# Starting each layer's first two adjacency tiles on the tensor engine before the last row block of the split features is ready

A Trainium2 kernel in raw Bass, reviewed for correctness before it was run.

## The reference

~~~python
import numpy as np
import jax
import jax.numpy as jnp
def _softmax(x, axis=-1):
    return jax.nn.softmax(x, axis=axis)
def _gelu(x):
    return jax.nn.gelu(x, approximate=True)
def _silu(x):
    return jax.nn.silu(x)
def _sigmoid(x):
    return jax.nn.sigmoid(x)
def _layernorm(x, axis=-1, eps=1e-05):
    m = jnp.mean(x, axis=axis, keepdims=True)
    v = jnp.var(x, axis=axis, keepdims=True)
    return (x - m) / jnp.sqrt(v + eps)
def _scatter_add(tgt, idx, src, axis=0):
    return tgt.at[idx].add(src)
def _segment_sum(src, seg, n):
    return jax.ops.segment_sum(src, seg, n)
kernel_name = 'mk_gnn_preln_d4_gnn_r8_a6dd3f'
def setup_inputs(seed: int=0):
    np.random.seed(seed)
    _w = jnp.asarray
    def _rec_inputs():
        import jax
        import jax.numpy as jnp
        _gk = jax.random.key(seed)
        x = -0.0008691 + 1 * jax.random.normal(jax.random.fold_in(_gk, 1), (6250, 64), jnp.float32)
        src = jax.random.randint(jax.random.fold_in(_gk, 2), (200000,), 0, 6250, jnp.int32)
        dst = jnp.minimum((6250 * jax.random.uniform(jax.random.fold_in(_gk, 3), (200000,)) ** 2.0).astype(jnp.int32), 49999)
        _o = jnp.argsort(dst, stable=True)
        src = src[_o]
        dst = dst[_o]
        edge_attr_16 = 5.96457e-05 + 0.999887 * jax.random.normal(jax.random.fold_in(_gk, 12), (200000, 16), jnp.float32)
        edge_attr_32 = 0.000102155 + 1.00015 * jax.random.normal(jax.random.fold_in(_gk, 13), (200000, 32), jnp.float32)
        return (x, src, dst, edge_attr_16, edge_attr_32)
    x, src, dst, edge_attr_16, edge_attr_32 = _rec_inputs()
    def _L0_gnn_setup():
        import jax, jax.numpy as jnp
        import numpy as np
        N_NODES = 2500
        N_EDGES = 80000
        H = 64
        E_FEAT = 16
        T = 2
        def _gru_cell(a, h, W_ih, W_hh, b_ih, b_hh):
            gi = a @ W_ih.T + b_ih
            gh = h @ W_hh.T + b_hh
            i_r, i_z, i_n = jnp.split(gi, 3, axis=1)
            h_r, h_z, h_n = jnp.split(gh, 3, axis=1)
            r = jax.nn.sigmoid(i_r + h_r)
            z = jax.nn.sigmoid(i_z + h_z)
            n = jnp.tanh(i_n + r * h_n)
            return (1.0 - z) * n + z * h
        key = jax.random.key(seed)
        ks = jax.random.split(key, 10)
        hv = jax.random.normal(ks[0], (N_NODES, H), dtype=jnp.float32)
        e = jax.random.normal(ks[1], (N_EDGES, E_FEAT), dtype=jnp.float32)
        src = jax.random.randint(ks[2], (N_EDGES,), 0, N_NODES, dtype=jnp.int32)
        dst = jax.random.randint(ks[3], (N_EDGES,), 0, N_NODES, dtype=jnp.int32)
        s = 0.1
        W_msg = jax.random.normal(ks[4], (T, 2 * H + E_FEAT, 2 * H), dtype=jnp.float32) * s
        b_msg = jax.random.normal(ks[5], (T, 2 * H), dtype=jnp.float32) * s
        W_ih = jax.random.normal(ks[6], (T, 3 * H, 2 * H), dtype=jnp.float32) * s
        W_hh = jax.random.normal(ks[7], (T, 3 * H, H), dtype=jnp.float32) * s
        b_ih = jax.random.normal(ks[8], (T, 3 * H), dtype=jnp.float32) * s
        b_hh = jax.random.normal(ks[9], (T, 3 * H), dtype=jnp.float32) * s
        return {'hv': hv, 'e': e, 'src': src, 'dst': dst, 'W_msg': W_msg, 'b_msg': b_msg, 'W_ih': W_ih, 'W_hh': W_hh, 'b_ih': b_ih, 'b_hh': b_hh}
    _L0_gnn_all = _L0_gnn_setup()
    _L0_gnn_in = {k: v for k, v in _L0_gnn_all.items() if k in ('W_msg', 'b_msg', 'W_ih', 'W_hh', 'b_ih', 'b_hh')}
    del _L0_gnn_all
    def _L1_gnn_setup():
        import jax, jax.numpy as jnp
        import numpy as np
        N_NODES = 12500
        def gcn_conv(x, src, dst, W, b, n_nodes):
            h = x @ W
            deg = jax.ops.segment_sum(jnp.ones_like(src, dtype=x.dtype), dst, num_segments=n_nodes)
            dinv = jax.lax.rsqrt(deg)
            norm = dinv[src] * dinv[dst]
            msgs = h[src] * norm[:, None]
            out = jax.ops.segment_sum(msgs, dst, num_segments=n_nodes)
            return out + b
        key = jax.random.key(seed)
        k1, k2, k3, k4 = jax.random.split(key, 4)
        in_dim, hid_dim, out_dim = (64, 128, 64)
        n_edges = 200000
        x = jax.random.normal(k1, (N_NODES, in_dim), dtype=jnp.float32)
        edge_index = jax.random.randint(k2, (2, n_edges), 0, N_NODES, dtype=jnp.int64)
        W1 = jax.random.normal(k3, (in_dim, hid_dim), dtype=jnp.float32) * (1.0 / np.sqrt(in_dim))
        W2 = jax.random.normal(k4, (hid_dim, out_dim), dtype=jnp.float32) * (1.0 / np.sqrt(hid_dim))
        b1 = jnp.zeros((hid_dim,), dtype=jnp.float32)
        b2 = jnp.zeros((out_dim,), dtype=jnp.float32)
        return {'x': x, 'edge_index': edge_index, 'W1': W1, 'b1': b1, 'W2': W2, 'b2': b2}
    _L1_gnn_all = _L1_gnn_setup()
    _L1_gnn_in = {k: v for k, v in _L1_gnn_all.items() if k in ('W1', 'b1', 'W2', 'b2')}
    del _L1_gnn_all
    def _L2_gnn_setup():
        import jax, jax.numpy as jnp
        import numpy as np
        N_NODES = 12500
        N_EDGES = 200000
        IN_CH = 64
        OUT_CH = 64
        EDGE_DIM = 16
        key = jax.random.key(seed)
        ks = jax.random.split(key, 8)
        x = jax.random.normal(ks[0], (N_NODES, IN_CH), dtype=jnp.float32)
        edge_index = jax.random.randint(ks[1], (2, N_EDGES), 0, N_NODES, dtype=jnp.int64)
        edge_attr = jax.random.normal(ks[2], (N_EDGES, EDGE_DIM), dtype=jnp.float32)
        W_l = jax.random.normal(ks[3], (IN_CH, OUT_CH), dtype=jnp.float32) / np.sqrt(IN_CH)
        b_l = jnp.zeros((OUT_CH,), dtype=jnp.float32)
        W_r = jax.random.normal(ks[4], (IN_CH, OUT_CH), dtype=jnp.float32) / np.sqrt(IN_CH)
        W_e = jax.random.normal(ks[5], (EDGE_DIM, OUT_CH), dtype=jnp.float32) / np.sqrt(EDGE_DIM)
        b_e = jax.random.normal(ks[6], (OUT_CH,), dtype=jnp.float32) * 0.01
        return {'x': x, 'edge_index': edge_index, 'edge_attr': edge_attr, 'W_l': W_l, 'b_l': b_l, 'W_r': W_r, 'W_e': W_e, 'b_e': b_e}
    _L2_gnn_all = _L2_gnn_setup()
    _L2_gnn_in = {k: v for k, v in _L2_gnn_all.items() if k in ('W_l', 'b_l', 'W_r', 'W_e', 'b_e')}
    del _L2_gnn_all
    def _L3_gnn_setup():
        import jax, jax.numpy as jnp
        import numpy as np
        N_NODES = 12500
        N_EDGES = 125000
        NODE_DIM = 64
        EDGE_DIM = 32
        HIDDEN = 64
        def _unif(key, shape, fan_in):
            bound = 1.0 / np.sqrt(fan_in)
            return jax.random.uniform(key, shape, jnp.float32, -bound, bound)
        key = jax.random.key(seed)
        ks = jax.random.split(key, 11)
        node_features = jax.random.normal(ks[0], (N_NODES, NODE_DIM), jnp.float32)
        edge_index = jax.random.randint(ks[1], (2, N_EDGES), 0, N_NODES, dtype=jnp.int64)
        edge_features = jax.random.normal(ks[2], (N_EDGES, EDGE_DIM), jnp.float32)
        in_dim = 2 * NODE_DIM + EDGE_DIM
        W1 = _unif(ks[3], (HIDDEN, in_dim), in_dim)
        b1 = _unif(ks[4], (HIDDEN,), in_dim)
        W2 = _unif(ks[5], (HIDDEN, HIDDEN), HIDDEN)
        b2 = _unif(ks[6], (HIDDEN,), HIDDEN)
        w_ih = _unif(ks[7], (3 * NODE_DIM, HIDDEN), NODE_DIM)
        w_hh = _unif(ks[8], (3 * NODE_DIM, NODE_DIM), NODE_DIM)
        b_ih = _unif(ks[9], (3 * NODE_DIM,), NODE_DIM)
        b_hh = _unif(ks[10], (3 * NODE_DIM,), NODE_DIM)
        return {'node_features': node_features, 'edge_index': edge_index, 'edge_features': edge_features, 'W1': W1, 'b1': b1, 'W2': W2, 'b2': b2, 'w_ih': w_ih, 'w_hh': w_hh, 'b_ih': b_ih, 'b_hh': b_hh}
    _L3_gnn_all = _L3_gnn_setup()
    _L3_gnn_in = {k: v for k, v in _L3_gnn_all.items() if k in ('W1', 'b1', 'W2', 'b2', 'w_ih', 'w_hh', 'b_ih', 'b_hh')}
    del _L3_gnn_all
    return {'x': x, 'src': src, 'dst': dst, 'edge_attr_16': edge_attr_16, 'edge_attr_32': edge_attr_32, 'L0_gnn_W_msg': _L0_gnn_in['W_msg'], 'L0_gnn_b_msg': _L0_gnn_in['b_msg'], 'L0_gnn_W_ih': _L0_gnn_in['W_ih'], 'L0_gnn_W_hh': _L0_gnn_in['W_hh'], 'L0_gnn_b_ih': _L0_gnn_in['b_ih'], 'L0_gnn_b_hh': _L0_gnn_in['b_hh'], 'L1_gnn_W1': _L1_gnn_in['W1'], 'L1_gnn_b1': _L1_gnn_in['b1'], 'L1_gnn_W2': _L1_gnn_in['W2'], 'L1_gnn_b2': _L1_gnn_in['b2'], 'L2_gnn_W_l': _L2_gnn_in['W_l'], 'L2_gnn_b_l': _L2_gnn_in['b_l'], 'L2_gnn_W_r': _L2_gnn_in['W_r'], 'L2_gnn_W_e': _L2_gnn_in['W_e'], 'L2_gnn_b_e': _L2_gnn_in['b_e'], 'L3_gnn_W1': _L3_gnn_in['W1'], 'L3_gnn_b1': _L3_gnn_in['b1'], 'L3_gnn_W2': _L3_gnn_in['W2'], 'L3_gnn_b2': _L3_gnn_in['b2'], 'L3_gnn_w_ih': _L3_gnn_in['w_ih'], 'L3_gnn_w_hh': _L3_gnn_in['w_hh'], 'L3_gnn_b_ih': _L3_gnn_in['b_ih'], 'L3_gnn_b_hh': _L3_gnn_in['b_hh']}
def reference(x, src, dst, edge_attr_16, edge_attr_32, L0_gnn_W_msg, L0_gnn_b_msg, L0_gnn_W_ih, L0_gnn_W_hh, L0_gnn_b_ih, L0_gnn_b_hh, L1_gnn_W1, L1_gnn_b1, L1_gnn_W2, L1_gnn_b2, L2_gnn_W_l, L2_gnn_b_l, L2_gnn_W_r, L2_gnn_W_e, L2_gnn_b_e, L3_gnn_W1, L3_gnn_b1, L3_gnn_W2, L3_gnn_b2, L3_gnn_w_ih, L3_gnn_w_hh, L3_gnn_b_ih, L3_gnn_b_hh):
    import jax
    import jax.numpy as jnp
    def _L0_gnn_ref(hv, e, src, dst, W_msg, b_msg, W_ih, W_hh, b_ih, b_hh):
        import jax, jax.numpy as jnp
        import numpy as np
        N_NODES = 2500
        N_EDGES = 80000
        H = 64
        E_FEAT = 16
        T = 2
        def _gru_cell(a, h, W_ih, W_hh, b_ih, b_hh):
            gi = a @ W_ih.T + b_ih
            gh = h @ W_hh.T + b_hh
            i_r, i_z, i_n = jnp.split(gi, 3, axis=1)
            h_r, h_z, h_n = jnp.split(gh, 3, axis=1)
            r = jax.nn.sigmoid(i_r + h_r)
            z = jax.nn.sigmoid(i_z + h_z)
            n = jnp.tanh(i_n + r * h_n)
            return (1.0 - z) * n + z * h
        num_nodes = hv.shape[0]
        num_rounds = W_msg.shape[0]
        for t in range(num_rounds):
            msg_in = jnp.concatenate([hv[dst], hv[src], e], axis=1)
            msgs = msg_in @ W_msg[t] + b_msg[t]
            a = jax.ops.segment_sum(msgs, dst, num_segments=num_nodes)
            hv = _gru_cell(a, hv, W_ih[t], W_hh[t], b_ih[t], b_hh[t])
        return hv
    def _L1_gnn_ref(x, edge_index, W1, b1, W2, b2):
        import jax, jax.numpy as jnp
        import numpy as np
        N_NODES = 12500
        def gcn_conv(x, src, dst, W, b, n_nodes):
            h = x @ W
            deg = jax.ops.segment_sum(jnp.ones_like(src, dtype=x.dtype), dst, num_segments=n_nodes)
            dinv = jax.lax.rsqrt(deg)
            norm = dinv[src] * dinv[dst]
            msgs = h[src] * norm[:, None]
            out = jax.ops.segment_sum(msgs, dst, num_segments=n_nodes)
            return out + b
        n = x.shape[0]
        loops = jnp.arange(n, dtype=edge_index.dtype)
        src = jnp.concatenate([edge_index[0], loops])
        dst = jnp.concatenate([edge_index[1], loops])
        h = gcn_conv(x, src, dst, W1, b1, n)
        h = jax.nn.relu(h)
        out = gcn_conv(h, src, dst, W2, b2, n)
        return out
    def _L2_gnn_ref(x, edge_index, edge_attr, W_l, b_l, W_r, W_e, b_e):
        import jax, jax.numpy as jnp
        import numpy as np
        N_NODES = 12500
        N_EDGES = 200000
        IN_CH = 64
        OUT_CH = 64
        EDGE_DIM = 16
        N = x.shape[0]
        row, col = (edge_index[0], edge_index[1])
        x_j = x[row]
        agg = jax.ops.segment_sum(x_j, col, num_segments=N)
        cnt = jax.ops.segment_sum(jnp.ones((row.shape[0],), x.dtype), col, num_segments=N)
        mean = agg / jnp.maximum(cnt, 1.0)[:, None]
        out = mean @ W_l + b_l + x @ W_r
        e = edge_attr @ W_e + b_e
        out = out + jnp.zeros_like(out).at[col].set(e)
        return out
    def _L3_gnn_ref(node_features, edge_index, edge_features, W1, b1, W2, b2, w_ih, w_hh, b_ih, b_hh):
        import jax, jax.numpy as jnp
        import numpy as np
        N_NODES = 12500
        N_EDGES = 125000
        NODE_DIM = 64
        EDGE_DIM = 32
        HIDDEN = 64
        def _unif(key, shape, fan_in):
            bound = 1.0 / np.sqrt(fan_in)
            return jax.random.uniform(key, shape, jnp.float32, -bound, bound)
        src, dst = (edge_index[0], edge_index[1])
        x = jnp.concatenate([node_features[src], node_features[dst], edge_features], axis=-1)
        h = jax.nn.relu(x @ W1.T + b1)
        messages = h @ W2.T + b2
        agg = jax.ops.segment_sum(messages, dst, num_segments=node_features.shape[0])
        gi = agg @ w_ih.T + b_ih
        gh = node_features @ w_hh.T + b_hh
        i_r, i_z, i_n = jnp.split(gi, 3, axis=-1)
        h_r, h_z, h_n = jnp.split(gh, 3, axis=-1)
        r = jax.nn.sigmoid(i_r + h_r)
        z = jax.nn.sigmoid(i_z + h_z)
        n = jnp.tanh(i_n + r * h_n)
        return (1.0 - z) * n + z * node_features
    edge_index = jnp.stack([src, dst])
    h = jnp.maximum(_layernorm(x, axis=-1), 0.0)
    x = x + _L0_gnn_ref(h, edge_attr_16, src, dst, L0_gnn_W_msg, L0_gnn_b_msg, L0_gnn_W_ih, L0_gnn_W_hh, L0_gnn_b_ih, L0_gnn_b_hh)
    h = jnp.maximum(_layernorm(x, axis=-1), 0.0)
    x = x + _L1_gnn_ref(h, edge_index, L1_gnn_W1, L1_gnn_b1, L1_gnn_W2, L1_gnn_b2)
    h = jnp.maximum(_layernorm(x, axis=-1), 0.0)
    x = x + _L2_gnn_ref(h, edge_index, edge_attr_16, L2_gnn_W_l, L2_gnn_b_l, L2_gnn_W_r, L2_gnn_W_e, L2_gnn_b_e)
    h = jnp.maximum(_layernorm(x, axis=-1), 0.0)
    x = x + _L3_gnn_ref(h, edge_index, edge_attr_32, L3_gnn_W1, L3_gnn_b1, L3_gnn_W2, L3_gnn_b2, L3_gnn_w_ih, L3_gnn_w_hh, L3_gnn_b_ih, L3_gnn_b_hh)
    return x
_drawn_inputs = setup_inputs
def setup_inputs(seed=0):
    import zlib
    import numpy as np
    out = dict(_drawn_inputs(seed))
    spreads = {'L1_gnn_b1': (0.0, 0.1), 'L1_gnn_b2': (0.0, 0.1), 'L2_gnn_b_l': (0.0, 0.1)}
    factors = {'L0_gnn_b_ih': 2.859,
     'L0_gnn_b_hh': 2.758,
     'L2_gnn_b_e': 8.0,
     'L3_gnn_b_ih': 5.555,
     'L3_gnn_b_hh': 7.973}
    for name, (base, spread) in spreads.items():
        noise = np.random.default_rng([zlib.crc32(name.encode()), seed]).standard_normal(out[name].shape)
        drawn = base * np.exp(spread * noise) if base else spread * noise
        out[name] = jnp.asarray(drawn.astype(out[name].dtype))
    for name, factor in factors.items():
        out[name] = (out[name] * factor).astype(out[name].dtype)
    return out
~~~

## The kernel before

This version passed the check below.

Parts that the change does not touch are left out, as marked.

~~~python
import concourse.bass as bass
from concourse import mybir
from contextlib import ExitStack
P = 128
N = 6250
E = 200000
H = 64
F16, F32 = 16, 32
NT = -(-N // P)
TB = 4
NB = -(-NT // TB)
NTP = NB * TB
CH = -(-E // P)
CHE = CH + 12
CHP = 13 * P
PAD_DST = 8191
GC = 6
TH = 3
GMAX = (CH + GC) * 171 >> 10
NG = -(-CH // GC)
RING = 8
AHEAD = 4
DEEP = 4
PAD_C = NG * GC
NV = NG - 1 + NT
VW = 316
SLOT = 64
VB = VW // 4 - 1
GL = NG + 3
FAR = 4096.0
SC = 6
SMAX = -(-(CH + 1) // (2 * SC))
RAW = 2 * 2 * SC
RBG = 4
RBLK = RBG * RAW
RBMAX = -(-SMAX // RBG)
EPS = 1e-5
DW = 8
WT = P // DW
NW = NT * WT
WL = 16
WK = 7
WP = NW // WK
WC = NT * DW
GW = 3
GF = 4
GS = GF + 2
NTQ = (NT + 3) // 4
CHB = CH + 5
DENSE = 4
ONES_F = 0x42600000
SHIFTED_F = 0x42000000
GWMAX = -(-(CH + GW) // GW)
TC = NT * P
E16W = F16 + 1
HX = H + 2 + E16W
SCALE = 8.0
BIG_BITS = 0x40404040
# ... lines 59 to 65 left out
ALU = mybir.AluOpType
ACT = mybir.ActivationFunctionType
AX = mybir.AxisListType.X
ds = bass.ds
def gnn(nc, D, out):
    with ExitStack() as ctx:
        def sb(name, shape, dt=f32):
            return ctx.enter_context(nc.sbuf_tensor(name, shape, dt))
        def ps(name, shape):
            return ctx.enter_context(nc.psum_tensor(name, shape, f32))
        def sem(name):
            return ctx.enter_context(nc.semaphore(name))
# ... lines 78 to 86 left out
        amat_w = [part(TC // 4) for _ in range(4)]
        amat = [a.bitcast(f8).rearrange("p (s d) -> p s d", d=P) for a in amat_w]
        pair = part3(NTP, 2 * H)
        auxT_w = part(NTP * P)
# ... lines 91 to 127 left out
        W = {k: sb("sb_" + k, list(a.shape)) for k, a in D.items() if k[0] == "w"}
        scr = sb("scr", [P, 3 * CHP])
        hsp = [a.bitcast(bf16).rearrange("p (t f) -> p t f", f=3 * H) for a in (scr[:, 0:NT * 3 * H // 2], hsp_odd)]
        cidx_i = scr[:, 0:CHP].bitcast(i32)
        cidx = scr[:, 2 * CHP:3 * CHP]
# ... lines 133 to 137 left out
        VR = 4
# ... lines 139 to 178 left out
        HI = GW * WC // 4
# ... lines 180 to 237 left out
        qblk = gath_w[:, 0:TB * H].rearrange("p (n f) -> p n f", f=H)
        qsp = hsp[1]
        hstage = late_part3(TB, HX)
        hT = late_part(TB * P)[0:HX, :]
        uT_odd = aT
        hT_odd = late[0:HX, 0:TB * P]
        rz = late_part3(TB, 2 * H)
        rest0 = late_part3(TB, H)
        rest1 = late_part3(TB, H)
        ps_all = ps("ps_all", [P, 8, 512])
        ps_front = ps_all[:, 0:3, :]
        ps_back = ps_all[:, 3:6, :]
        ps_flat = ps_all[:, :, :].rearrange("p b c -> p (b c)")
        ps_sums = ps_flat[:, 0:NT * SLOT].rearrange("p (t c) -> p t c", c=SLOT)[:, :, 0:3 * E16W]
        ps_zz = ps_front[:, 0:2, :]
        ps_t = ps_front[:, 2, :]
        ps_a = ps_back[:, 0, :]
        ps_m = ps_back[:, 1, :]
        ps_acc = ps_back[:, 2, :]
        ps_z = [ps_zz[:, 0, :], ps_zz[:, 1, :]]
        ps_g_odd = ps_zz[:, :, :].rearrange("p b (c f) -> p (b c) f", f=256)
        ps_g = ps_all[:, 6:8, :].rearrange("p b (c f) -> p (b c) f", f=256)
        ps_d = ps_all[:, 6:8, :]
        ps_pq = ps_acc[:, :].rearrange("p (n f) -> p n f", f=2 * H)
        edge_z = [z[:, :, 0:2 * 3 * H].rearrange("p b (c k f) -> p b c k f", c=2, k=3) for z in (ps_front, ps_back)]
        bank_w = [ps_z[0], ps_z[1], ps_t, ps_a]
        bank_c = [ps_t, ps_a, ps_m]
        table = nc.dram_tensor("table", (NT * P, 3 * H), bf16).ap()
        ptable = nc.dram_tensor("ptable", (NT * P, H), f32).ap()
        a_dram = nc.dram_tensor("a_dram", (NT, P, TC // 4), f32).ap()
        low_dram = nc.dram_tensor("low_dram", (CHP * P,), bf16).ap()
        s_x = sem("s_x")
        s_load = sem("s_load")
        s_cst = sem("s_cst")
        s_cum = sem("s_cum")
        s_rel = sem("s_rel")
        s_mask = sem("s_mask")
        s_ones = sem("s_ones")
        s_cumd = sem("s_cumd")
        s_mm = sem("s_mm")
        s_dst = sem("s_dst")
        s_edge = sem("s_edge")
        s_zero = sem("s_zero")
        s_bnd = sem("s_bnd")
        s_bndf = sem("s_bndf")
        s_tab = sem("s_tab")
        s_wsem = sem("s_wsem")
        s_keys = sem("s_keys")
        s_woh = [sem(f"s_woh{i}") for i in range(GS)]
        s_win = sem("s_win")
        s_winf = [sem(f"s_winf{i}") for i in range(GF)]
        s_at = [sem("s_at0"), sem("s_at1")]
        s_ast = [sem("s_ast0"), sem("s_ast1")]
        s_atf = [sem("s_atf0"), sem("s_atf1")]
        s_build = sem("s_build")
        s_al = [sem(f"s_al{j}") for j in range(4)]
        s_alf = [sem(f"s_alf{j}") for j in range(4)]
        s_or = sem("s_or")
        s_d = sem("s_d")
        s_df = sem("s_df")
        s_sp1 = sem("s_sp1")
        s_sp2 = sem("s_sp2")
        s_hsp = sem("s_hsp")
        s_flag1 = sem("s_flag1")
        s_flag = sem("s_flag")
        s_v = sem("s_v")
        s_pool = sem("s_pool")
        s_sq = sem("s_sq")
        s_sqd = sem("s_sqd")
        s_oh = sem("s_oh")
        s_ohT = sem("s_ohT")
        s_seg = [sem(f"s_seg{b}") for b in range(TH)]
        s_e16 = sem("s_e16")
        s_e3 = sem("s_e3")
        s_e2 = sem("s_e2")
        s_st = sem("s_st")
        s_last = sem("s_last")
        s_lg = sem("s_lg")
        s_lgd = sem("s_lgd")
        s_hrdy = sem("s_hrdy")
        s_tw = sem("s_tw")
        s_twd = sem("s_twd")
        s_idx = sem("s_idx")
        s_g = [sem(f"s_g{j}") for j in range(GC)]
        s_gf = [sem(f"s_gf{b}") for b in range(TH)]
        s_acc = sem("s_acc")
        s_accf = sem("s_accf")
        s_et = [sem(f"s_et{q}") for q in range(DEEP)]
        s_db = [sem(f"s_db{q}") for q in range(DEEP)]
        s_sg = sem("s_sg")
        s_done = sem("s_done")
        s_vt = sem("s_vt")
        s_cols = sem("s_cols")
        s_ge = sem("s_ge")
        s_rows = sem("s_rows")
        s_dl = sem("s_dl")
        s_low = sem("s_low")
        s_lowd = sem("s_lowd")
        s_row = [sem(f"s_row{r}") for r in range(RING)]
        s_land = sem("s_land")
        s_free = sem("s_free")
        s_y = sem("s_y")
        s_z = sem("s_z")
        s_r1 = sem("s_r1")
        s_rl = sem("s_rl")
        s_auxT = sem("s_auxT")
        s_wc = sem("s_wc")
        s_wcd = sem("s_wcd")
        s_stg = sem("s_stg")
        s_tp = sem("s_tp")
        s_stgf = sem("s_stgf")
        s_uT = sem("s_uT")
        s_hT = sem("s_hT")
        s_a = sem("s_a")
        s_aT = sem("s_aT")
        s_gt = sem("s_gt")
        s_gtf = sem("s_gtf")
        s_rz = sem("s_rz")
        s_rzf = sem("s_rzf")
        s_cd = sem("s_cd")
        s_cdd = sem("s_cdd")
# ... lines 359 to 417 left out
        SPLIT = [(0, 13), (13, 26), (26, 39), (39, NT)]
        PT_B = 8
        PT_SPLIT = [(0, PT_B * TB), (PT_B * TB, NT)]
        block = ctx.enter_context(nc.Block())
        @block.sync
        def _(sp):
# ... lines 424 to 457 left out
            def write_table(k):
                sp.dma_start(table.rearrange("(t p) f -> p t f", p=P), hsp[k % 2][:, :, :]).then_inc(s_tw, 16)
                sp.wait_ge(s_tw, 16)
                sp.sem_inc(s_tw, -16)
# ... lines 462 to 509 left out
        def _(pool):
# ... lines 511 to 533 left out
            pool.memset(zrow_h[:, :], 0.0)
            pool.memset(ones_c[:, :], 1.0).then_inc(s_ones, 1)
            pool.memset(flag[:, :], 0)
            pool.memset(aux[:, :, :], 0.0).then_inc(s_zero, 1)
            pool.wait_ge(s_tab, 1)
            pool.sem_inc(s_tab, -1)
            pool.wait_ge(s_e16, 16)
            for n in range(NV):
                pool.wait_ge(s_e2, n + 1)
                pool.tensor_tensor(eparts[:, n % VR, 2, :, :], eparts[:, n % VR, 1, :, :], eparts_h[:, n % VR, 1, :, :],
                                   ALU.subtract).then_inc(s_e3, 1)
            pool.wait_ge(s_last, 1)
            pool.sem_inc(s_last, -1)
            for t in range(NT):
                pool.indirect_dma_start(last_rows[:, t, :], None, D["e16"],
                                        bass.IndirectOffsetOnAxis(ap=last_i[:, t:t + 1], axis=0)).then_inc(s_lg, 16)
            pool.wait_ge(s_lg, 16 * NT)
            pool.sem_inc(s_lgd, 1)
            def spread():
                pool.wait_ge(s_twd, 1)
                pool.sem_inc(s_twd, -1)
                with pool.Fori(0, NT) as t:
                    lo, ng = load_range(pool, t)
                    with pool.Fori(0, ng) as g:
                        c = first_chunk(pool, lo, g)
                        for b in range(TH):
                            pool.wait_ge(s_gf[b], 1)
                            pool.sem_inc(s_gf[b], -1)
                            pool.tensor_copy(idx_st[:, 2 * b:2 * b + 2], src_i[:, ds(c + 2 * b, 2)]).then_inc(s_idx, 1)
                            pool.wait_ge(s_idx, 1)
                            pool.sem_inc(s_idx, -1)
                            for j in (2 * b, 2 * b + 1):
                                pool.indirect_dma_start(
                                    gath[:, j, :], None, table,
                                    bass.IndirectOffsetOnAxis(ap=idx_st[:, j:j + 1], axis=0)).then_inc(s_g[j], 16)
            pool.wait_ge(s_flag, 1)
            pool.sem_inc(s_flag, -1)
            big = pool.value_load(flag[0:1, 0:1], min_val=0, max_val=1)
            def after(ins):
                ins.then_inc(s_pool, 1)
                pool.wait_ge(s_pool, 1)
                pool.sem_inc(s_pool, -1)
            def split_block(parts, n):
                pool.wait_ge(s_hb, 1)
                pool.sem_inc(s_hb, -1)
                r0, r1 = rest0[:, 0:n, :], rest1[:, 0:n, :]
                after(pool.tensor_copy(r0, qblk[:, 0:n, :]))
                pool.sem_inc(s_qf, 1)
                after(pool.tensor_copy(parts[:, :, 0:H], r0))
                after(pool.tensor_tensor(r1, r0, parts[:, :, 0:H], ALU.subtract))
                after(pool.tensor_copy(parts[:, :, H:2 * H], r1))
                after(pool.tensor_tensor(r0, r1, parts[:, :, H:2 * H], ALU.subtract))
                after(pool.tensor_copy(parts[:, :, 2 * H:3 * H], r0))
            def split_blocks(k):
                to = hsp[(k + 1) % 2]
                with pool.Fori(0, NB - 1) as b:
                    split_block(to[:, ds(b * TB, TB), :], TB)
                t = (NB - 1) * TB
                split_block(to[:, t:NT, :], NT - t)
                pool.sem_inc(s_hsp, 1)
                if k < 4:
                    pool.sem_inc(s_hrdy, 1)
            for k in range(5):
                with pool.If(big):
                    spread()
                split_blocks(k)
            pool.wait_ge(s_twd, 1)
            pool.sem_inc(s_twd, -1)
            pool.sem_inc(s_free, RING)
            for g in range(NG):
                pool.wait_ge(s_free, 1)
                pool.sem_inc(s_free, -1)
                for j in range(GC):
                    pool.indirect_dma_start(
                        grow[:, g % RING, j, :], None, ptable,
                        bass.IndirectOffsetOnAxis(ap=src_i[:, g * GC + j:g * GC + j + 1], axis=0)).then_inc(s_row[g % RING], 16)
        @block.scalar
        def _(act):
            def norm():
                act.wait_ge(s_sq, 1)
                act.sem_inc(s_sq, -1)
                act.activation(pair[:, :, 0:H], pair[:, :, H:], ACT.Square).then_inc(s_sqd, 1)
                act.wait_ge(s_sq, 1)
                act.sem_inc(s_sq, -1)
                act.activation(rstd[:, :], rstd[:, :], ACT.Sqrt).then_inc(s_sqd, 1)
            def copy_uT(to=uT):
                act.wait_ge(s_tp, 1)
                act.sem_inc(s_tp, -1)
                act.sem_inc(s_stgf, 1)
                act.copy(to[:, :], ps_t[:, :]).then_inc(s_uT, 1)
            def copy_hT(to=hT):
                act.copy(to[:, :], ps_m[0:HX, :]).then_inc(s_hT, 1)
            def sigmoid(g):
                act.wait_ge(s_gt, 1)
                act.sem_inc(s_gt, -1)
                act.wait_ge(s_rzf, 1)
                act.sem_inc(s_rzf, -1)
                act.activation(rz[:, :, :], g[:, :, H:3 * H], ACT.Sigmoid).then_inc(s_rz, 1)
            def gates(g):
                sigmoid(g)
                tanh()
            def tanh():
                act.wait_ge(s_cd, 1)
                act.sem_inc(s_cd, -1)
                act.activation(cand[:, :, :], cand[:, :, :], ACT.Tanh).then_inc(s_th, 1)
            def gru():
                act.preload_act_table(ACT.Sigmoid)
                def turned(b):
                    copy_uT((uT, uT_odd)[b % 2])
                    copy_hT((hT, hT_odd)[b % 2])
                turned(0)
                turned(1)
                for b in range(NB):
                    sigmoid((ps_g, ps_g_odd)[b % 2])
                    if b + 2 < NB:
# ... lines 649 to 696 left out
            def build_tile(b):
                act.wait_ge(s_atf[b], 1)
                act.sem_inc(s_atf[b], -1)
                for w in range(WT):
                    act.wait_ge(s_win, 1)
                    act.sem_inc(s_win, -1)
                    act.sem_inc(s_woh[w % GF], 1)
                    act.activation(amat[b][:, :, w * DW:(w + 1) * DW],
                                   bank_w[w % GF][:, 0:WC].rearrange("p (s d) -> p s d", d=DW), ACT.Copy,
                                   scale=1.0 / SCALE, saturate=False).then_inc(s_winf[w % GF], 1)
# ... lines 707 to 722 left out
            norm()
            split(hsp[0], h, split_rest, SCALE)
            act.wait_ge(s_low, 1)
            act.sem_inc(s_low, -1)
# ... lines 727 to 785 left out
        def _(pe):
# ... lines 787 to 815 left out
                    for j in range(GC):
                        pe.matmul(z[:, j // 2, j % 2 * 3 * H:(j % 2 + 1) * 3 * H], onehotT[:, m, j * P:(j + 1) * P],
                                  qsp[:, ds(t, 1), :], start=j % 2 == 0, stop=False)
                    for b in range(TH):
                        last = pe.matmul(edge_z[m % 2][:, b, :, 0, :], e32t[:, m, b * P:(b + 1) * P],
                                         W["w_e3"][:, :].rearrange("p (c f) -> p c f", f=H), start=False, stop=True)
                    last.then_inc(s_z, 1)
                def seg(m):
                    pe.wait_ge(s_rl, 1)
                    pe.sem_inc(s_rl, -1)
                    for j in range(GC):
                        last = pe.matmul(ps_d[:, m % 2, 0:3 * H], masks[:, m, :, j], msg_h[:, m, j, :, :],
                                         start=j == 0, stop=j == GC - 1)
                    last.then_inc(s_sg, 1)
                def visit(n, m, t):
                    if n is None or n + 2 < NV:
                        new(t, (m + 2) % DEEP)
                    seg(m)
                new(0, 0)
                t1 = pe.value_load(visit_tab[0:1, 0:1, 2, 3:4].rearrange("o b w -> o (b w)"), min_val=0, max_val=NT - 1)
                new(t1, 1)
                all_visits(pe, 3, 4, visit)
            def front(u, hh):
                pe.wait_ge(s_stg, 1)
                pe.sem_inc(s_stg, -1)
                if u:
                    for j in range(TB):
                        last = pe.transpose(ps_t[:, j * P:(j + 1) * P], stage[:, j, :], ident[:, :])
                if hh:
                    for j in range(TB):
                        last = pe.transpose(ps_m[0:HX, j * P:(j + 1) * P], hstage[:, j, :], ident[:, :])
                last.then_inc(s_tp, 1)
            def turned():
                pe.wait_ge(s_uT, 1)
                pe.sem_inc(s_uT, -1)
                pe.wait_ge(s_hT, 1)
                pe.sem_inc(s_hT, -1)
            def gate_products(k, odd=False):
                g, u, hh = (ps_g_odd, uT_odd, hT_odd) if odd else (ps_g, uT, hT)
                for j in range(TB):
                    col = slice(j * P, (j + 1) * P)
                    pe.matmul(g[:, j, :], hh[:, col], W[f"w_h{k}"][:, :], start=True, stop=False)
                    last = pe.matmul(g[:, j, 0:3 * H], u[:, col], W[f"w_i{k}"][:, :], start=False, stop=True)
                last.then_inc(s_gt, 1)
            def gru(k):
                front(True, True)
                turned()
                front(True, True)
                for b in range(NB):
                    if b == NB - 1:
                        pe.wait_ge(s_cdd, 1)
                        pe.sem_inc(s_cdd, -1)
                    gate_products(k, b % 2 == 1)
                    if b + 1 < NB:
                        turned()
                    if b + 2 < NB:
                        front(True, True)
            def tile(k, b):
                pe.wait_ge(s_al[b], 16)
                pe.sem_inc(s_al[b], -16)
                pe.wait_ge(s_df, 1)
                pe.sem_inc(s_df, -1)
                for i in range(NT):
                    last = pe.matmul(ps_z[b % 2][:, 0:3 * H], amat[b][:, i, :], hsp[k % 2][:, i, :],
                                     start=(i == 0), stop=(i == NT - 1))
                last.then_inc(s_d, 1)
            def dense(k):
                with pe.Fori(0, NT // 4):
                    for b in range(4):
                        tile(k, b)
                tile(k, 0)
            def late_rows():
                pe.wait_ge(s_hst, 1)
                pe.sem_inc(s_hst, -1)
                for j in range(TB):
                    last = pe.transpose(ps_m[0:HX, j * P:(j + 1) * P], hstage[:, j, :], ident[:, :])
                last.then_inc(s_tp, 1)
            def late_products():
                pe.wait_ge(s_hT, 1)
                pe.sem_inc(s_hT, -1)
                pe.wait_ge(s_accf, 1)
                pe.sem_inc(s_accf, -1)
                for j in range(TB):
                    last = pe.matmul(ps_pq[:, j, :], hT[0:H + 2, j * P:(j + 1) * P], W["w_pq"][:, :], start=True, stop=True)
                last.then_inc(s_pq, 1)
            def layer(k, first=None, second=None, hh=None, pq=False):
                def turn():
                    front(True, hh is not None)
                def product(b):
                    pe.wait_ge(s_uT, 1)
                    pe.sem_inc(s_uT, -1)
                    first(b).then_inc(s_a, 1)
                def gates():
                    if hh is None:
                        pe.wait_ge(s_aT, 1)
                        pe.sem_inc(s_aT, -1)
                    else:
                        turned()
                    pe.wait_ge(s_gtf, 1)
                    pe.sem_inc(s_gtf, -1)
                    if hh is None:
                        for j in range(TB):
                            last = second(j, slice(j * P, (j + 1) * P))
                        last.then_inc(s_gt, 1)
                    else:
                        gate_products(hh)
                def block(b, late, tiles=(None, None, None)):
                    if tiles[0] is not None:
                        tile(k, tiles[0])
                    turn()
                    if tiles[1] is not None:
                        tile(k, tiles[1])
                    if hh is not None:
                        gates()
                    else:
                        product(b)
                    if late:
                        late_rows()
                    if tiles[2] is not None:
                        tile(k, tiles[2])
                    if late:
                        late_products()
                    if hh is None:
                        gates()
                pe.wait_ge(s_hsp, 1)
                pe.sem_inc(s_hsp, -1)
                with pe.If(big):
                    spread(k)
                    block(0, False)
                    with pe.Fori(1, NB) as b:
                        block(b, pq)
                with pe.Else():
                    for j in range(TB):
                        tile(k, j)
                    if pq:
                        block(0, False, (0, 1, 2))
                        tile(k, 3)
                    with pe.Fori(2 if pq else 1, NB - 1) as b:
                        block(b - 1, pq, (0, 1, 2))
                        tile(k, 3)
                    tile(k, 0)
                    block(NB - 2, pq)
                    block(NB - 1, pq)
                if pq:
                    late_rows()
                    late_products()
            def build_tile(t, dense=False):
                if True:
                    for k in range(WT):
                        if k == 0:
                            mores = load_runs(pe, more_tab[0:1, ds(t, 1), 0, :].rearrange("o t w -> o (t w)"),
                                              (GWMAX - 1,))
                        i, rest, more = k % GF, GF + k % 2, mores[k]
                        pe.wait_ge(s_winf[i], 1)
                        pe.sem_inc(s_winf[i], -1)
                        def product(u, j, **flags):
                            return pe.matmul(bank_w[i][:, 0:WC], oh_lo[u][:, j, :], oh_hi[u][:, j, :],
                                             **{"start": False, "stop": False, **flags})
                        pe.wait_ge(s_wsem, 1)
                        pe.sem_inc(s_wsem, -1)
                        product(i, 0, start=True)
                        for j in range(1, GW - 1):
                            product(i, j)
                        with pe.If(more):
                            with pe.Fori(0, more):
                                for u in (GF, GF + 1) if dense else (rest,):
                                    pe.wait_ge(s_wsem, 1)
                                    pe.sem_inc(s_wsem, -1)
                                    for j in range(GW):
                                        m = product(u, j)
                                    m.then_inc(s_woh[u], 1)
                        product(i, GW - 1, stop=True).then_inc(s_win, 1)
            pe.wait_ge(s_cst, 1)
            for k in range(13):
                pe.wait_ge(s_bnd, k + 1)
                for a in range(2):
                    for half in range(2):
                        m = pe.matmul(bank_w[2 * a + half][0:1, 0:NW // 2], vcol_h[:, 0:1],
                                      bounds[k % 8 * 2 + a][:, half * (NW // 2):(half + 1) * (NW // 2)],
                                      start=k == 0, stop=k == 12)
                m.then_inc(s_bndf, 1)
            pe.wait_ge(s_ones, 1)
            pe.sem_inc(s_ones, -1)
            pe.wait_ge(s_vt, 1)
            pe.sem_inc(s_vt, -1)
            for k in range(3):
                m = pe.matmul(ps_acc[:, k:k + 1], rowg[:, k, 0:P].rearrange("o p -> o p"), ones_c[0:1, 0:1], start=True, stop=True)
            m.then_inc(s_cols, 1)
            pe.wait_ge(s_ge, 1)
            pe.sem_inc(s_ge, -1)
            pe.matmul(ps_d[0:1, 0, 0:VW], vcol_h[:, 0:1], ge_visit, start=True, stop=True)
            pe.matmul(ps_d[0:1, 1, 0:VW], vcol_h[:, 1:2], ge_visit, start=True, stop=True)
            pe.matmul(ps_m[0:1, 0:GL], vcol_h[:, 1:2], ge_here[:, 0:GL], start=True, stop=True).then_inc(s_rows, 1)
            pe.wait_ge(s_tab, 1)
            pe.sem_inc(s_tab, -1)
            pe.wait_ge(s_e16, 16)
            def zero_sums(stop):
                for b in range(-(-NT * SLOT // 512)):
                    last = pe.matmul(ps_all[:, b, :], zrow_h[0:1, 0:P],
                                     zrow_h[0:1, 0:SLOT].unsqueeze(1).broadcast_to([1, 512 // SLOT, SLOT]),
                                     start=not stop, stop=stop)
                return last
            zero_sums(False)
            def feature_sums(n, t):
                to = ps_flat[:, ds(t * SLOT, 3 * E16W)].rearrange("p (k f) -> p k f", k=3)
                pe.wait_ge(s_mask, n + 1)
                pe.wait_ge(s_e3, n + 1)
                for j in range(SC):
                    last = pe.matmul(to, otile[:, n % VR, :, j], eparts_h[:, n % VR, :, j, :],
                                     start=False, stop=False)
                last.then_inc(s_st, 1)
            for n in range(NV):
                if n % 4 == 0:
                    tiles = visit_tiles(pe, n // 4)
                feature_sums(n, tiles[n % 4])
            zero_sums(True).then_inc(s_st, 1)
            pe.wait_ge(s_cum, 1)
            pe.sem_inc(s_cum, -1)
            pe.matmul(ps_acc[:, 0:NTP], later[:, :], deg[:, :], start=True, stop=False)
            pe.matmul(ps_acc[:, 0:NTP], ones_sq[:, :], rstd[:, :], start=False, stop=True).then_inc(s_cumd, 1)
            pe.wait_ge(s_load, 16 * n_load)
            for k in range(3):
                pe.matmul(bank_c[k][0:HX, 0:256], ident[0:HX, 0:HX], W[f"w_h{k}"][:, :], start=True, stop=False)
                pe.matmul(bank_c[k][0:HX, 0:3 * H], W[f"w_x{k}"][:, :], W[f"w_i{k}"][:, :], start=False, stop=True)
                pe.matmul(bank_c[k][:, 256:256 + 3 * H], W[f"w_a{k}"][:, :], W[f"w_i{k}"][:, :], start=True,
                          stop=True).then_inc(s_wc, 1)
            pe.wait_ge(s_wcd, 3)
            pe.sem_inc(s_wcd, -3)
            pe.wait_ge(s_build, 1)
            pe.sem_inc(s_build, -1)
            with pe.Fori(0, DENSE) as t:
                build_tile(t, True)
            with pe.Fori(DENSE, NT) as t:
                build_tile(t)
            pe.wait_ge(s_stg, 1)
            pe.sem_inc(s_stg, -1)
            for b in range(NB):
                if b >= 2:
                    pe.wait_ge(s_hT, 1)
                    pe.sem_inc(s_hT, -1)
                for j in range(TB):
                    last = pe.transpose((ps_m, ps_acc)[b % 2][0:H, j * P:(j + 1) * P], aux[:, b * TB + j, :], ident[:, :])
                last.then_inc(s_tp, 1)
            pe.wait_ge(s_hT, 2)
            pe.sem_inc(s_hT, -2)
            pe.sem_inc(s_auxT, 1)
            pe.wait_ge(s_hsp, 1)
            pe.sem_inc(s_hsp, -1)
            dense(0)
            pe.wait_ge(s_or, 1)
            pe.sem_inc(s_or, -1)
            pe.matmul(ps_m[0:1, 0:1], ones_c[:, :], lohi[:, 7:8], start=True, stop=True).then_inc(s_flag1, 1)
            pe.wait_ge(s_flag, 1)
            pe.sem_inc(s_flag, -1)
            big = pe.value_load(flag[0:1, 0:1], min_val=0, max_val=1)
            with pe.If(big):
                spread(0)
            gru(0)
            layer(1, hh=1)
            layer(2, lambda b: pe.matmul(ps_a[:, :], W["w_c1"][:, :], uT[:, :], start=True, stop=True),
                  lambda j, col: pe.matmul(ps_g[:, j, 0:H], aT[:, col], W["w_c2"][:, :], start=True, stop=True))
            pe.wait_ge(s_hsp, 1)
            pe.sem_inc(s_hsp, -1)
            with pe.If(big):
                spread(3)
            with pe.Else():
                dense(3)
            def mean(b):
                pe.matmul(ps_a[:, :], W["w_l"][:, :], uT[:, :], start=True, stop=False)
                return pe.matmul(ps_a[:, :], W["w_le"][:, :], auxT[:, ds(b * (TB * P), TB * P)], start=False, stop=True)
            layer(4, mean, lambda j, col: pe.transpose(ps_g[:, j, 0:H], aT[0:H, col], ident[0:H, 0:H]), pq=True)
            pe.wait_ge(s_hsp, 1)
            pe.sem_inc(s_hsp, -1)
            edge_net()
            gru(2)
        @block.vector
        def _(v):
            def link(ins):
                ins.then_inc(s_v, 1)
                v.wait_ge(s_v, 1)
                v.sem_inc(s_v, -1)
            def block_of(buf, b):
                return buf[:, ds(b * TB, TB), :]
            def norm():
                link(v.reduce_sum(mu[:, :], x[:, :, :], AX))
                link(v.tensor_scalar(mu[:, :], mu[:, :], 1.0 / H, None, ALU.mult))
                v.tensor_tensor(pair[:, :, H:], x[:, :, :], bc(mu[:, :], H), ALU.subtract).then_inc(s_sq, 1)
                v.wait_ge(s_sqd, 1)
                v.sem_inc(s_sqd, -1)
                link(v.reduce_sum(rstd[:, :], pair[:, :, 0:H], AX))
                link(v.tensor_scalar(rstd[:, :], rstd[:, :], 1.0 / H, EPS, ALU.mult, ALU.add))
                v.reciprocal(rstd[:, :], rstd[:, :]).then_inc(s_sq, 1)
                v.wait_ge(s_sqd, 1)
                v.sem_inc(s_sqd, -1)
                v.wait_ge(s_auxT, 1)
                v.sem_inc(s_auxT, -1)
                link(v.tensor_copy(aux_s, aux[:, :, 0:E16W]))
                link(v.scalar_tensor_tensor(out=h[:, :, :], in0=pair[:, :, H:], scalar=0.0,
                                            in1=bc(rstd[:, :], H), op0=ALU.max, op1=ALU.mult))
                link(v.memset(pair[:, NT:, 0:H], 0.0))
            def norm_block(b):
                xb = block_of(x, b)
                link(v.reduce_sum(mu4[:, :], xb, AX))
                link(v.tensor_scalar(mu4[:, :], mu4[:, :], 1.0 / H, None, ALU.mult))
                link(v.tensor_tensor(cand[:, :, :], xb, bc(mu4[:, :], H), ALU.subtract))
                link(v.tensor_tensor(dif[:, :, :], cand[:, :, :], cand[:, :, :], ALU.mult))
                link(v.reduce_sum(rstd4[:, :], dif[:, :, :], AX))
                link(v.tensor_scalar(rstd4[:, :], rstd4[:, :], 1.0 / H, EPS, ALU.mult, ALU.add))
                v.reciprocal(rstd4[:, :], rstd4[:, :]).then_inc(s_sq, 1)
                v.wait_ge(s_sqd, 1)
                v.sem_inc(s_sqd, -1)
                link(v.scalar_tensor_tensor(out=block_of(h, b), in0=cand[:, :, :], scalar=0.0,
                                            in1=bc(rstd4[:, :], H), op0=ALU.max, op1=ALU.mult))
            def make_onehots(c, b):
                v.wait_ge(s_seg[b], 1)
                v.sem_inc(s_seg[b], -1)
                v.tensor_tensor(onehot[:, 2 * b:2 * b + 2, :], bc(dst_s[:, ds(c + 2 * b, 2)], P),
                                itile[:, :].unsqueeze(1).broadcast_to([P, 2, P]), ALU.is_equal).then_inc(s_oh, 1)
            def tile_sum(t):
                v.wait_ge(s_acc, 1)
                v.sem_inc(s_acc, -1)
                link(v.tensor_reduce(pair[:, ds(t, 1), 0:H],
                                     ps_acc[:, 0:3 * H].rearrange("p (k f) -> p f k", k=3), AX, ALU.add))
                v.sem_inc(s_accf, 1)
            def spread():
                with v.Fori(0, NT) as t:
                    lo, ng = load_range(v, t)
                    link(v.tensor_scalar(itile[:, :], iota_h[:, 0:P], tbase[:, ds(t, 1)], None, ALU.subtract))
                    with v.Fori(0, ng) as g:
                        c = first_chunk(v, lo, g)
# ... lines 1146 to 1293 left out
            def layer(staged, update, early=None, phases=True, pq=None):
# ... lines 1295 to 1298 left out
                def red(j):
                    v.wait_ge(s_d, 1)
                    v.sem_inc(s_d, -1)
                    v.sem_inc(s_alf[j], 1)
                    link(v.tensor_reduce(stage[:, j, 0:H], ps_z[j % 2][:, 0:3 * H].rearrange("p (k f) -> p f k", k=3),
                                         AX, ALU.add))
                    v.sem_inc(s_df, 1)
# ... lines 1306 to 1408 left out
            def first_sums():
                v.sem_inc(s_hsp, 1)
                low_rows()
                def tile(t, b):
                    v.wait_ge(s_d, 1)
                    v.sem_inc(s_d, -1)
                    link(v.tensor_tensor(ored, ored, amat[b].rearrange("p s d -> p (s d)").bitcast(i32),
                                         ALU.bitwise_or))
                    v.sem_inc(s_alf[b], 1)
                    link(v.tensor_reduce(pair[:, ds(t, 1), 0:H],
                                         ps_z[b % 2][:, 0:3 * H].rearrange("p (k f) -> p f k", k=3), AX, ALU.add))
                    v.sem_inc(s_df, 1)
                with v.Fori(0, NT // 4) as i:
                    for b in range(4):
                        tile(i * 4 + b, b)
                tile(NT - 1, 0)
            def build_tile(t, dense=False):
                v.wait_ge(s_keys, 1)
# ... lines 1427 to 1607 left out
            norm()
            split(hsp[0], h, split_rest, SCALE)
            v.sem_inc(s_hrdy, 1)
            link(v.memset(ored, 0))
# ... lines 1612 to 1678 left out
def kernel(**inputs):
# ... lines 1680 to 1682 left out
    I = {k: np.asarray(a) for k, a in inputs.items()}
# ... lines 1684 to 1697 left out
    A = {
# ... lines 1699 to 1727 left out
    A = {k: np.ascontiguousarray(a) for k, a in A.items()}
    nc = bacc.Bacc("TRN2", target_bir_lowering=False, num_devices=1)
    D = {k: nc.dram_tensor("in_" + k, a.shape, mybir.dt.from_np(a.dtype), kind="ExternalInput").ap()
         for k, a in A.items()}
    out = nc.dram_tensor("out_nm", (P, NTP * H), f32, kind="ExternalOutput").ap()
# ... lines 1733 to 1737 left out
~~~

## The change

The adjacency products of a layer after the first used to wait until the pool engine had split all 49 row tiles of the node features into bf16 parts. The change adds a semaphore `s_most`, given once the first 48 row tiles are split, so the tensor engine can run 48 of the 49 products of tiles 0 and 1 while the last block is being split. It then waits on `s_hsp`, adds the final product to both open PSUM groups and continues with whole tiles. `dense(3)`, the non-sparse path of `layer`, and the edge network's entry all use the new pair of waits.

~~~diff
--- before.py
+++ after.py
@@ -297,8 +297,9 @@
         s_df = sem("s_df")
         s_sp1 = sem("s_sp1")
         s_sp2 = sem("s_sp2")
         s_hsp = sem("s_hsp")
+        s_most = sem("s_most")
         s_flag1 = sem("s_flag1")
         s_flag = sem("s_flag")
         s_v = sem("s_v")
         s_pool = sem("s_pool")
@@ -587,8 +588,9 @@
             def split_blocks(k):
                 to = hsp[(k + 1) % 2]
                 with pool.Fori(0, NB - 1) as b:
                     split_block(to[:, ds(b * TB, TB), :], TB)
+                pool.sem_inc(s_most, 1)
                 t = (NB - 1) * TB
                 split_block(to[:, t:NT, :], NT - t)
                 pool.sem_inc(s_hsp, 1)
                 if k < 4:
@@ -869,22 +871,43 @@
                     if b + 1 < NB:
                         turned()
                     if b + 2 < NB:
                         front(True, True)
-            def tile(k, b):
+            MOST = (NB - 1) * TB
+            def products(k, b, i0, i1):
+                for i in range(i0, i1):
+                    last = pe.matmul(ps_z[b % 2][:, 0:3 * H], amat[b][:, i, :], hsp[k % 2][:, i, :],
+                                     start=(i == 0), stop=(i == NT - 1))
+                return last
+            def tile_ready(b):
                 pe.wait_ge(s_al[b], 16)
                 pe.sem_inc(s_al[b], -16)
                 pe.wait_ge(s_df, 1)
                 pe.sem_inc(s_df, -1)
-                for i in range(NT):
-                    last = pe.matmul(ps_z[b % 2][:, 0:3 * H], amat[b][:, i, :], hsp[k % 2][:, i, :],
-                                     start=(i == 0), stop=(i == NT - 1))
-                last.then_inc(s_d, 1)
+            def tile(k, b):
+                tile_ready(b)
+                products(k, b, 0, NT).then_inc(s_d, 1)
+            def all_rows():
+                pe.wait_ge(s_hsp, 1)
+                pe.sem_inc(s_hsp, -1)
+            def first_tiles(k):
+                for b in range(2):
+                    tile_ready(b)
+                    products(k, b, 0, MOST)
+                all_rows()
+                for b in range(2):
+                    products(k, b, MOST, NT).then_inc(s_d, 1)
+                for b in range(2, TB):
+                    tile(k, b)
             def dense(k):
-                with pe.Fori(0, NT // 4):
+                first_tiles(k)
+                with pe.Fori(1, NT // 4):
                     for b in range(4):
                         tile(k, b)
                 tile(k, 0)
+            def most_rows():
+                pe.wait_ge(s_most, 1)
+                pe.sem_inc(s_most, -1)
             def late_rows():
                 pe.wait_ge(s_hst, 1)
                 pe.sem_inc(s_hst, -1)
                 for j in range(TB):
@@ -936,18 +959,17 @@
                     if late:
                         late_products()
                     if hh is None:
                         gates()
-                pe.wait_ge(s_hsp, 1)
-                pe.sem_inc(s_hsp, -1)
+                most_rows()
                 with pe.If(big):
+                    all_rows()
                     spread(k)
                     block(0, False)
                     with pe.Fori(1, NB) as b:
                         block(b, pq)
                 with pe.Else():
-                    for j in range(TB):
-                        tile(k, j)
+                    first_tiles(k)
                     if pq:
                         block(0, False, (0, 1, 2))
                         tile(k, 3)
                     with pe.Fori(2 if pq else 1, NB - 1) as b:
@@ -1058,10 +1080,8 @@
                 last.then_inc(s_tp, 1)
             pe.wait_ge(s_hT, 2)
             pe.sem_inc(s_hT, -2)
             pe.sem_inc(s_auxT, 1)
-            pe.wait_ge(s_hsp, 1)
-            pe.sem_inc(s_hsp, -1)
             dense(0)
             pe.wait_ge(s_or, 1)
             pe.sem_inc(s_or, -1)
             pe.matmul(ps_m[0:1, 0:1], ones_c[:, :], lohi[:, 7:8], start=True, stop=True).then_inc(s_flag1, 1)
@@ -1073,20 +1093,20 @@
             gru(0)
             layer(1, hh=1)
             layer(2, lambda b: pe.matmul(ps_a[:, :], W["w_c1"][:, :], uT[:, :], start=True, stop=True),
                   lambda j, col: pe.matmul(ps_g[:, j, 0:H], aT[:, col], W["w_c2"][:, :], start=True, stop=True))
-            pe.wait_ge(s_hsp, 1)
-            pe.sem_inc(s_hsp, -1)
+            most_rows()
             with pe.If(big):
+                all_rows()
                 spread(3)
             with pe.Else():
                 dense(3)
             def mean(b):
                 pe.matmul(ps_a[:, :], W["w_l"][:, :], uT[:, :], start=True, stop=False)
                 return pe.matmul(ps_a[:, :], W["w_le"][:, :], auxT[:, ds(b * (TB * P), TB * P)], start=False, stop=True)
             layer(4, mean, lambda j, col: pe.transpose(ps_g[:, j, 0:H], aT[0:H, col], ident[0:H, 0:H]), pq=True)
-            pe.wait_ge(s_hsp, 1)
-            pe.sem_inc(s_hsp, -1)
+            most_rows()
+            all_rows()
             edge_net()
             gru(2)
         @block.vector
         def _(v):
~~~

## The check

The check is the build for the chip, then a run in the instruction-level simulator with its race detector on. The run must end, and the outputs must be finite and agree with the reference within bounds. The ways it can end:

A. it passes
B. a data race: two accesses to the same memory (SBUF, PSUM or DRAM) that nothing orders, a PSUM bank conflict among them
C. a semaphore race: a wait that different increments can meet, or an increment or clear that is not ordered with a wait and can change what the wait sees
D. deadlock or hang: instructions wait on each other for ever, whether the build finds the cycle, the simulator stops, or the run times out
E. NaN or inf turns up in an output or on the way
F. wrong values: finite, but they differ from the reference by more than the check allows
G. a read of memory that was never written or still holds another tile's data, or an access out of bounds
H. the build refuses the kernel: no space, an operand or instruction that the hardware rules do not allow, or a check of the builder such as low-precision accumulation
I. the chip stops the program with an error

## The review, before the run

**Sizes.** NT = 49, TB = 4, NB = 13, so `MOST = (NB - 1) * TB` = 48. `products(k, b, MOST, NT)` is exactly one matmul, with `stop` true. `first_tiles` covers tiles 0 to 3, `pe.Fori(1, NT // 4)` covers 4 to 47, and `tile(k, 0)` is tile 48. The tile count is unchanged.

**Semaphore counts.**
- `s_most`: the pool gives 5, one per `split_blocks(k)`. The takers are layers 1 and 2, the `dense(3)` entry, layer 4 and the edge network, which is 5.
- `s_hsp`: vector gives 1 in `first_sums` and the pool gives 5. Each of the 6 uses takes one, either in `first_tiles` or through the explicit `all_rows()` on the `big` branches and before `edge_net()`. Balanced.
- A later pool increment follows the previous PE decrement through `s_d`, vector and `s_hb`, so neither semaphore is ambiguous.

**Pool side.** Every write in `split_block` goes through `after(...)`, which waits for completion. `pool.sem_inc(s_most, 1)` therefore covers rows 0 to 47, and the last block writes only row 48. Safe.

**Two open groups.** Tiles 0 and 1 accumulate in `ps_z[0]` and `ps_z[1]`, which are different banks. By the Trainium skill's PSUM page, a group start clears bits only in its own bank, so interleaving the groups is legal. `first_tiles` takes two `s_df` tokens before giving any `s_d`. Two buffers imply two tokens, so no deadlock is visible.

**GRU to layer 1.** `ps_g_odd` shares banks 0 and 1, and its last use is block 11. `s_most` needs block 11's `s_hb`, which comes after those reads. Safe.

**`dense(0)`: least trusted.** The old code ran `pe.wait_ge(s_hsp, 1)` before it. That wait is removed and no `most_rows()` replaces it, because vector never gives `s_most`.
- PE now does `pe.sem_inc(s_auxT, 1)`, then `tile_ready(0)`, then 48 matmuls reading `hsp[0][:, 0:48, :]`. Tile 1 follows with another 48. Only then does `all_rows()` wait for vector's `s_hsp`.
- Vector's `norm()` waits on that same `s_auxT` before it even writes `h`. `split(hsp[0], h, split_rest, SCALE)` runs later still, shared with the scalar engine.
- So 96 matmuls read `hsp[0]` with only `s_al[b]` and `s_df` in front of them. `s_al` signals the reload of `amat` from DRAM, which has no data dependence on the split. `s_df` signals that a PSUM buffer is free.
- Neither wait is about `hsp[0]`. They would cover it only if the first `s_df` or `s_alf` tokens, in unshown code, were given after the split. No visible line does this.
- `hsp[0]` overlays `scr`, so early reads would also pick up old index data.

**`dense(3)` to `layer(4)`.** Tile 48 uses `ps_z[0]`, and so does tile 0 of the next layer.
- With two tokens, the take for that tile 0 is covered by the return of tile 47, not tile 48. Previously `s_hsp` closed this gap.
- `s_most` promises only blocks 0 to 11, while tile 48 belongs to block 12.
- `s_al[0]` does not close it either, because `red` gives `s_alf[j]` before its `tensor_reduce`.
- If vector updates block 11 before reducing tile 48, PE's write and vector's read of bank 0 are unordered. The same PSUM page requires accesses to one bank and quadrant by two engines to be kept apart.
- After layers 1 and 2 this is closed, because `block(NB - 1, pq)` makes PE wait on `s_stg` for the last block.

**Other points.** Product order within each sum is unchanged, so numerics match if the order holds. One extra semaphore and no new buffers make a build refusal unlikely.

Chances: A 25%, B 62%, C 3%, D 3%, E 2%, F 3%, G 1%, H 1%, I 0%.

Forecast: B

## The result

The version produced NaN or inf.

~~~text
NonfiniteError: scr has 38 nan elements, 0.15462239583333331%
~~~

## The repair

A later version passed the same check. Against the failing version:

~~~diff
--- before.py
+++ after.py
@@ -884,19 +884,19 @@
                 pe.wait_ge(s_df, 1)
                 pe.sem_inc(s_df, -1)
             def tile(k, b):
                 tile_ready(b)
                 products(k, b, 0, NT).then_inc(s_d, 1)
             def all_rows():
                 pe.wait_ge(s_hsp, 1)
                 pe.sem_inc(s_hsp, -1)
             def first_tiles(k):
-                for b in range(2):
+                for b in (1, 0):
                     tile_ready(b)
                     products(k, b, 0, MOST)
                 all_rows()
                 for b in range(2):
                     products(k, b, MOST, NT).then_inc(s_d, 1)
                 for b in range(2, TB):
                     tile(k, b)
             def dense(k):
                 first_tiles(k)
@@ -1075,19 +1075,23 @@
                 if b >= 2:
                     pe.wait_ge(s_hT, 1)
                     pe.sem_inc(s_hT, -1)
                 for j in range(TB):
                     last = pe.transpose((ps_m, ps_acc)[b % 2][0:H, j * P:(j + 1) * P], aux[:, b * TB + j, :], ident[:, :])
                 last.then_inc(s_tp, 1)
             pe.wait_ge(s_hT, 2)
             pe.sem_inc(s_hT, -2)
             pe.sem_inc(s_auxT, 1)
-            dense(0)
+            all_rows()
+            with pe.Fori(0, NT // 4):
+                for b in range(4):
+                    tile(0, b)
+            tile(0, 0)
             pe.wait_ge(s_or, 1)
             pe.sem_inc(s_or, -1)
             pe.matmul(ps_m[0:1, 0:1], ones_c[:, :], lohi[:, 7:8], start=True, stop=True).then_inc(s_flag1, 1)
             pe.wait_ge(s_flag, 1)
             pe.sem_inc(s_flag, -1)
             big = pe.value_load(flag[0:1, 0:1], min_val=0, max_val=1)
             with pe.If(big):
                 spread(0)
             gru(0)
~~~

## Which parts matter

Each of these was run through the same check:

- only the part of the repair at lines 893 to 893 (from `for b in range(2):`) of the failing version: produced NaN or inf, as before
- only the part of the repair at lines 1084 to 1084 (from `dense(0)`) of the failing version: failed with a data race ("PsumBankConflict: PSUM bank conflict (core 0): PE WRITE(ps_all) and the earlier DVE READ(ps_all) both use PSUM bank 0, partitions 0-31, and nothing orders them: the earlier instruction is DVE instruction #3682 and engine PE is only synchronized with DVE instructions through #3681. Two engines may not access one 2048-byte PSUM bank within the same 32-partition quadrant at the same time, reads included and whether or not their bytes overlap (here partitions 0-127 on DVE and 0-127 on PE): the bank is one single-ported RAM per partition and the hardware does")

## Why

**The fault behind the message.** The change removes `pe.wait_ge(s_hsp, 1)` and its decrement in front of `dense(0)` and moves that wait into `first_tiles`. There it stands after `products(k, b, 0, MOST)` for both b = 0 and b = 1. For layers 1 to 4 an earlier guard, `most_rows()`, was added. For `dense(0)` none was added, and a `most_rows()` there would have had no giver, because only `split_blocks` on the pool engine gives `s_most`. The first split is made by the scalar and vector engines, and it is announced to the tensor engine by `v.sem_inc(s_hsp, 1)` in `first_sums`.

**Order of events.**
- The tensor engine gives `s_auxT` and passes `tile_ready(0)`, which waits on `s_al[0]` and `s_df`. It then reads rows 0 to 47 of `hsp[0]`.
- Vector can finish `norm()` only after that same `s_auxT`. It still has to write `h` and run `split(hsp[0], h, split_rest, SCALE)`.
- Nothing printed holds the reads back until the data is there.

**The tool's numbers.** 38 is 0.154622…% of 24576, and 24576 = 128 × 192. That is exactly one moving operand `hsp[k % 2][:, i, :]`, with 3H = 192. `hsp[0]` is a bf16 view of `scr[:, 0:NT * 3 * H // 2]`, that is columns 0 to 4703. This range includes `cidx_i` and most of `cidx`. Bytes left there as int32 or fp32 are read as bf16, and such patterns can be NaN. 38 NaNs among 24576 elements fit stale data better than never-written memory. Which earlier contents they are, and which product read them, is not shown.

**A second fault, hidden by the first.** A layer has 49 tiles: 12 groups of 4, then `tile(k, 0)`. The last one, tile 48, uses `ps_z[0]`, which is bank 0, and tile 47 used `ps_z[1]`. The next layer's tile 0 uses bank 0 again, so the alternation breaks at the seam. With two `s_df` tokens (their first gift is in left-out lines), the take for that tile 0 is met by the return of tile 47, which frees bank 1. Tile 48 may still be under reduction in bank 0. The old wait on `s_hsp` covered this, since the last row block needs tile 48. `s_most` covers blocks 0 to 11 only.

The run with only the `dense(0)` repair shows this fault. It reports PE writing bank 0 against a DVE read, with PE ordered through #3681 and the read at #3682. The message does not name the seam. From the visible lines it is most likely `dense(3)` to `layer(4)`, because `block(NB - 1, pq)` closes the seams after layers 1 and 2 with `s_stg`, and `gru(0)` stands between `dense(0)` and layer 1.

**The repair.**
- `all_rows()` before the first product of layer 0 restores the missing order. The loop is written out after it because `first_tiles` would take `s_hsp` a second time, and only one is given by then.
- `for b in (1, 0):` makes tile 1 take the token from tile 47 (bank 1) and tile 0 take the one from tile 48 (bank 0). Each take now matches the bank that its token freed.

Each part alone fails: the changed order alone leaves the NaN, the restored wait alone leaves the bank conflict. Together they pass. Both are cures, since each supplies an order that was missing. The final products and `s_d` stay in the order 0, 1, and the other `most_rows()` and `all_rows()` calls are left as they were.

Whether the race detector would also have reported the early read of `hsp[0]` is not run.

## On a chip

By the code, yes: nothing printed holds the tensor engine back from reading `hsp[0]` before it is written, so stale bits could enter layer 0's sums as NaN or wrong numbers. The second fault would do harm too if the accesses overlapped: the Trainium skill's PSUM page says that two engines on one bank and quadrant raise `PSUM_COLLISION`, with mostly wrong data for the reader. Neither was run on a chip.

## The review in hindsight

The review named the cause and chose another letter. The deciding step was that "That wait is removed and no `most_rows()` replaces it, because vector never gives `s_most`", followed by checking that neither `s_al` nor `s_df` says anything about `hsp[0]`.

It also found the second fault, which the bank conflict under a partial repair supports: "the take for that tile 0 is covered by the return of tile 47, not tile 48".

What went wrong is the step from fault to first symptom. It wrote that "early reads would also pick up old index data" and stopped there, with 2% on E. The printed index views of those bytes of `scr` are int32 and fp32, and `hsp[0]` reads them through `a.bitcast(bf16)`. Raw 16-bit halves of fp32 words can be NaN patterns, and 48 operands of 24576 elements each are read per tile.

The order of the two accesses may also have mattered. The unordered pair is an early read and a later write, so the bad operand is consumed at the read, before the write that would complete the pair has run. A check on operand values can speak first. The bitcast and the order of the two engines were both in the printed code.

## What to carry to other kernels

When a wait is moved later or split into a partial and a full signal, list every caller of the shared routine and name who gives the partial signal for each; a first pass filled by another engine may have no giver. Then look for what the old wait also ordered: here it closed the reuse of a PSUM bank at a seam where an odd tile count breaks two-bank alternation, while the free tokens did not say which bank they freed. When a read runs ahead of its write in a buffer that shares bytes with another dtype, expect a NaN report as well as a race report.
